# A change to a kernel

A Trainium2 kernel in Tile for eight cores. Each change is traced through the code before it is run; then its result is given, and at the end why.

## The inputs

From the reference program:

~~~python
kernel_name = 'mk_vit_tower_d1_tok_img256_e98e00'
~~~

The reference program's inputs, by name, type and shape, before any split over the cores:

~~~text
x: bfloat16 [4, 64, 512, 64]
L0_tok_W: bfloat16 [256, 1152]
L0_attn_Wq: bfloat16 [256, 256]
L0_attn_bq: bfloat16 [256]
L0_attn_Wk: bfloat16 [256, 256]
L0_attn_bk: bfloat16 [256]
L0_attn_Wv: bfloat16 [256, 256]
L0_attn_bv: bfloat16 [256]
L0_attn_decay: bfloat16 [256]
L0_attn_ln1_g: bfloat16 [256]
L0_attn_ln1_b: bfloat16 [256]
L0_attn_W1: bfloat16 [1024, 256]
L0_attn_b1: bfloat16 [1024]
L0_attn_W2: bfloat16 [256, 1024]
L0_attn_b2: bfloat16 [256]
L0_attn_ln2_g: bfloat16 [256]
L0_attn_ln2_b: bfloat16 [256]
L0_ffn_router_w: bfloat16 [8, 256]
L0_ffn_w1: bfloat16 [8, 256, 256]
L0_ffn_b1: bfloat16 [8, 256]
L0_ffn_w2: bfloat16 [8, 256, 256]
L0_ffn_b2: bfloat16 [8, 256]
~~~

## The kernel

This version passes the check below. Lines that stand in the diff are not repeated here, as marked.

~~~python
# ... lines 1 to 3 stand in the diff
BF = mybir.dt.bfloat16
F32 = mybir.dt.float32
ACTF = mybir.ActivationFunctionType
ALU = mybir.AluOpType
GROUPS = [list(range(8))]
EPS = 1e-5
NCH = 4
EVEN = [("r", 0), ("r", 2), ("r", 4), ("r", 6), ("r", 8), ("i", 2), ("i", 4), ("i", 6)]
ODD = [("r", 1), ("r", 3), ("r", 5), ("r", 7), ("i", 1), ("i", 3), ("i", 5), ("i", 7)]
def input_shard_spec():
# ... lines 14 to 30 stand in the diff
    x = ins["x"]
    pe, act, dve, pool, sp = nc.tensor, nc.scalar, nc.vector, nc.gpsimd, nc.sync
    import contextlib
    with contextlib.ExitStack() as es:
        const = es.enter_context(tc.sbuf_pool(name="const", bufs=1))
        work = es.enter_context(tc.sbuf_pool(name="work", bufs=2))
        small = es.enter_context(tc.sbuf_pool(name="small", bufs=4))
        ps_mm = es.enter_context(tc.psum_pool(name="ps_mm", bufs=3))
        ps_tr = es.enter_context(tc.psum_pool(name="ps_tr", bufs=2))
        ps_tk = es.enter_context(tc.psum_pool(name="ps_tk", bufs=3))
        early_cm = tc.sbuf_pool(name="early", bufs=1)
        early = early_cm.__enter__()
        def etile(shape, dt, name):
            return early.tile(shape, dt, name=name)
        def ctile(shape, dt, name):
# ... lines 46 to 54 stand in the diff
        xst = etile([128, 64, 4, 32], BF, "xst")
        xs = etile([128, 4, 4, 17, 32], BF, "xs")
        xv = x[0].rearrange("c (m h r) v -> h c m (r v)", h=2, r=4)
        for q in range(4):
            for h in range(2):
                (sp if h == 0 else act).dma_start(
                    out=xst[h * 64:(h + 1) * 64, q * 16:(q + 1) * 16].rearrange("c m r v -> c m (r v)"),
                    in_=xv[h, :, q * 16:(q + 1) * 16])
        xe = ctile([128, 32], BF, "xe")
        for h in range(2):
            pool.dma_start(out=xe[h * 64:(h + 1) * 64], in_=x[0, :, 511, :])
        wnat = {}
        for nm in ("Wk", "Wv", "Wq"):
            wnat[nm] = etile([128, 2, 256], BF, nm + "n")
            pool.dma_start(out=wnat[nm][:], in_=ins["L0_attn_" + nm].rearrange("(a p) k -> p a k", p=128))
        vrow = etile([48, 128], BF, "vrow")
        vecs = [("decay", "L0_attn_decay", 2), ("bq", "L0_attn_bq", 2), ("bk", "L0_attn_bk", 2),
                ("bv", "L0_attn_bv", 2), ("g1", "L0_attn_ln1_g", 2), ("be1", "L0_attn_ln1_b", 2),
                ("g2", "L0_attn_ln2_g", 2), ("be2", "L0_attn_ln2_b", 2), ("b1", "L0_attn_b1", 8),
                ("eb1", "L0_ffn_b1", 16)]
        vcol = {}
        row = 0
        for i, (nm, key, n) in enumerate(vecs):
            vcol[nm] = row
            src = ins[key]
            src = (src.rearrange("e f -> (e f)") if len(src.shape) == 2 else src).rearrange("(a p) -> a p", p=128)
            (sp if i % 2 else pool).dma_start(out=vrow[row:row + n, :], in_=src)
            row += n
        NV = row
        b2row = ctile([1, 256], BF, "b2row")
        sp.dma_start(out=b2row[:], in_=ins["L0_attn_b2"].rearrange("(o k) -> o k", o=1))
        eb2 = ctile([8, 256], BF, "eb2")
        sp.dma_start(out=eb2[:], in_=ins["L0_ffn_b2"][:, :])
        rwn = etile([8, 256], BF, "rwn")
        sp.dma_start(out=rwn[:], in_=ins["L0_ffn_router_w"][:, :])
        w1n = etile([128, 8, 256], BF, "w1n")
        sp.dma_start(out=w1n[:], in_=ins["L0_attn_W1"].rearrange("(a p) k -> p a k", p=128))
        w2n = etile([128, 2, 1024], BF, "w2n")
        sp.dma_start(out=w2n[:], in_=ins["L0_attn_W2"].rearrange("(a p) k -> p a k", p=128))
        ew1 = ctile([128, 8, 2, 256], BF, "ew1")
        ew2 = ctile([128, 8, 2, 256], BF, "ew2")
        sp.dma_start(out=ew1[:], in_=ins["L0_ffn_w1"].rearrange("e (a p) k -> p e a k", p=128))
# ... lines 97 to 116 stand in the diff
            if evac_n[0] % 2:
                act.copy(o, i)
            else:
                dve.tensor_copy(o, i)
        wT = etile([128, 8, 256], BF, "wT")
        wp = etile([128, 2, 16, 64], BF, "wp")
        wv = wtok[:].rearrange("p a (k c) -> p a k c", c=64)
        for a in range(2):
            dve.tensor_copy(wp[:, a, 0:5], wv[:, a, 0:9:2])
            dve.tensor_copy(wp[:, a, 5:8], wv[:, a, 11:16:2])
            dve.tensor_copy(wp[:, a, 8:12], wv[:, a, 1:8:2])
            dve.tensor_copy(wp[:, a, 12:16], wv[:, a, 10:17:2])
        for cp in range(4):
            pt = ps_tr.tile([128, 2, 256], BF, name="pt", tag="tr")
            for k in range(2):
                ch = cp * 2 + k
                for a in range(2):
                    pe.transpose(pt[:, k, a * 128:(a + 1) * 128],
                                 wp[:, a, 2 * ch:2 * ch + 2].rearrange("p t c -> p (t c)"), ident[:])
            evac(wT[:, cp * 2:cp * 2 + 2], pt[:])
        weff = etile([128, 4, 2, 256], BF, "weff")
        for rp in range(2):
            pA = ps_mm.tile([128, 2, 256], F32, name="pA", tag="mm")
            pB = ps_mm.tile([128, 2, 256], F32, name="pB", tag="mm")
            for k in range(2):
                r = rp * 2 + k
                for par, pp in ((0, pA), (1, pB)):
                    for c in range(4):
                        ch = par * 4 + c
                        pe.matmul(pp[:, k], lhsT=kmat[:, ch * 4 + r], rhs=wT[:, ch], start=c == 0, stop=c == 3)
            sA = work.tile([128, 2, 256], F32, name="sA", tag="sA")
            act.copy(sA[:], pA[:])
            dve.tensor_add(weff[:, rp * 2:rp * 2 + 2, 0], sA[:], pB[:])
            dve.tensor_sub(weff[:, rp * 2:rp * 2 + 2, 1], sA[:], pB[:])
        ptv = ps_tr.tile([128, 48], BF, name="ptv", tag="tr")
        pe.transpose(ptv[:, 0:NV], vrow[0:NV, :], ident[0:NV, 0:NV])
        vec = ctile([128, 48], F32, "vec")
        dve.tensor_copy(vec[:, 0:NV], ptv[:, 0:NV])
        def V(nm, i):
            return vec[:, vcol[nm] + i:vcol[nm] + i + 1]
        def transpose_w(dst, blocks):
            for b0 in range(0, len(blocks), 4):
                pt = ps_tr.tile([128, 4, 128], BF, name="pt", tag="tr")
                for k, s in enumerate(blocks[b0:b0 + 4]):
                    pe.transpose(pt[:, k], s, ident[:])
                evac(dst[:, b0:b0 + 4], pt[:])
        wT_qkv = {}
        for nm in ("Wk", "Wv", "Wq"):
            t = ctile([128, 4, 128], BF, nm + "T")
# ... lines 166 to 174 stand in the diff
        rwT = ctile([128, 2, 8], BF, "rwT")
        dve.tensor_copy(rwT[:], prw[:])
        dpow = ctile([128, 2, 2048], BF, "dpow")
        dec = ctile([128, 2, 512], F32, "dec")
        dlo = etile([128, 2, 64], F32, "dlo")
        dhi = etile([128, 2, 32], F32, "dhi")
        for m in range(2):
            dve.tensor_copy(dec[:, m], V("decay", m).to_broadcast([128, 512]))
            pool.tensor_copy(dlo[:, m, 0:1], V("decay", m))
            pool.memset(dhi[:, m, 0:1], 1.0)
            n = 1
            while n < 64:
                pool.tensor_scalar(dlo[:, m, n:2 * n], dlo[:, m, 0:n], dlo[:, m, n - 1:n], None, op0=ALU.mult)
                n *= 2
            pool.tensor_copy(dhi[:, m, 1:2], dlo[:, m, 63:64])
            n = 1
            while n < 32:
# ... lines 192 to 217 stand in the diff
                    pe.transpose(pt[:, i], src(i)[:, m * 128:(m + 1) * 128], ident[:])
                pv = pt[:].rearrange("p i (nl v) -> p i nl v", v=32) if perm else pt[:].rearrange("p a b -> p (a b)")
                if gname is None:
# ... lines 221 to 232 stand in the diff
                for k in range(2):
                    n_mm = 0
                    for s in range(2):
                        i = ip * 2 + k + s
                        lo = 4 * j + (1 if i == 4 else 0)
                        for r in range(4):
# ... lines 239 to 277 stand in the diff
        pe.transpose(pc[:], cend[:], ident_f[:])
        csend = ctile([2, 128], F32, "csend")
        dve.tensor_copy(csend[:], pc[:])
        cbuf = ctile([2, 9, 128], F32, "cbuf")
        crecv = ctile([2, 8, 128], F32, "crecv")
# ... lines 283 to 288 stand in the diff
        csel = ctile([2, 128], F32, "csel")
        odd = nc.vector.snap(pid % 2)
        slot = nc.vector.snap(pid * odd, min_val=0, max_val=7)
        dve.tensor_copy(csel[:], cbuf[:, bass.ds(slot, 1), :].rearrange("p o f -> p (o f)"))
        pc2 = ps_tr.tile([128, 2], F32, name="pc2", tag="tr")
# ... lines 294 to 348 stand in the diff
                for k2 in range(2):
                    i = ip * 2 + k2
                    for k in range(8):
                        pe.matmul(p[:, k2], lhsT=g1T[:, k, i * 128:(i + 1) * 128],
# ... lines 353 to 371 stand in the diff
            lg = small.tile([128, 4, 8], F32, name="lg", tag="lg")
            dve.tensor_copy(lg[:], pl[:])
            top = small.tile([128, 4, 8], F32, name="top", tag="top")
            for i in range(4):
                dve.max(top[:, i], lg[:, i])
            ex = small.tile([128, 4, 8], F32, name="ex", tag="ex")
# ... lines 378 to 392 stand in the diff
            dve.reciprocal(S2[:], S2[:])
# ... lines 394 to 431 stand in the diff
                                                     remote_sem=cc.sems[0], repeat="R p f -> S p R f")
                cc.wait_inc(cc.sems[0], inc, acquire=[every[:]])
            for b in range(4):
# ... lines 435 to 442 stand in the diff
~~~

## The check

Each version is built for the chip and then run in the instruction-level simulator with its race detector on. The run must end, and the outputs must be finite and agree with the reference within bounds. A version can fail by a data race, a semaphore race, a deadlock, NaN or inf, wrong values, a read of memory that it has not written, or a refusal by the build. The simulator fills memory that was never written with NaN and refuses most reads of bytes that still belong to an earlier tile. Tile gives a tile its slot at its first write; tiles of one tag take their slots in the order in which the code first writes them, while other ready work may be reordered; a deadlock over slots is found when the kernel is built.

## Change 1, to the kernel above

~~~diff
--- before.py
+++ after.py
@@ -1,3 +1,4 @@
+import ml_dtypes
 import numpy as np
 import concourse.bass as bass
 from concourse import mybir
@@ -14,17 +15,18 @@
     return {"x": (("core_a", "core_b"), None, None, "hbm")}
 def _col(item):
     return item[1] * 64 + (576 if item[0] == "i" else 0)
-def _dft_table():
-    t = np.zeros((128, 8, 4, 2), np.float32)
+def _dft_blocks():
+    t = np.zeros((2, 64, 8, 4, 2, 64), np.float32)
     items = EVEN + ODD
+    eye = np.eye(64, dtype=np.float32)
     for ch in range(8):
         for a in range(2):
             kind, f = items[2 * ch + a]
             for r in range(4):
                 for h in range(2):
                     th = 2 * np.pi * f * (h * 4 + r) / 16
-                    t[a * 64:(a + 1) * 64, ch, r, h] = (np.cos(th) if kind == "r" else -np.sin(th)) / 4
-    return t.reshape(128, 64)
+                    t[a, :, ch, r, h] = eye * ((np.cos(th) if kind == "r" else -np.sin(th)) / 4)
+    return t.reshape(128, 32 * 128).astype(ml_dtypes.bfloat16)
 def kernel(tc, ins, outs):
     nc = tc.nc
     out = outs[0]
@@ -46,9 +48,9 @@
             return const.tile(shape, dt, name=name)
         wtok = etile([128, 2, 1152], BF, "wtok")
         sp.dma_start(out=wtok[:], in_=ins["L0_tok_W"].rearrange("(a p) k -> p a k", p=128))
-        coef = etile([128, 64], F32, "coef")
-        coef_d = nc.inline_tensor(_dft_table(), name="dft_table")
-        act.dma_start(out=coef[:], in_=coef_d[:, :])
+        kmat = etile([128, 32, 128], BF, "kmat")
+        kmat_d = nc.inline_tensor(_dft_blocks(), name="dft_blocks")
+        act.dma_start(out=kmat[:].rearrange("p a b -> p (a b)"), in_=kmat_d[:, :])
         ident_d = nc.inline_tensor(np.eye(128, dtype=np.float32), name="ident_tab")
         ident_f = ctile([128, 128], F32, "ident_f")
         act.dma_start(out=ident_f[:], in_=ident_d[:, :])
@@ -97,20 +99,10 @@
         sp.dma_start(out=ew2[:], in_=ins["L0_ffn_w2"].rearrange("e (a p) k -> p e a k", p=128))
         ident = ctile([128, 128], BF, "ident")
         dve.tensor_copy(ident[:], ident_f[:])
-        stack = etile([128, 64], BF, "stack")
-        dve.tensor_add(stack[:], ident_f[:, 0:64], ident_f[:, 64:128])
-        kmat = etile([128, 32, 128], BF, "kmat")
-        for ch in range(8):
-            (dve if ch % 2 == 0 else pool).tensor_tensor(
-                out=kmat[:, ch * 4:(ch + 1) * 4].rearrange("p r (h c) -> p (r h) c", h=2),
-                in0=stack[:].unsqueeze(1).to_broadcast([128, 8, 64]),
-                in1=coef[:, ch * 8:(ch + 1) * 8].unsqueeze(2).to_broadcast([128, 8, 64]),
-                op=ALU.mult)
         ones = ctile([1, 128], BF, "ones")
         dve.memset(ones[:], 1.0)
         mhalf = ctile([128, 4], F32, "mhalf")
         dve.memset(mhalf[:], -0.5)
-        pool.tensor_copy(xs[:, :, 0, 16], xe[:].unsqueeze(1).to_broadcast([128, 4, 32]))
         evac_n = [0]
         def evac(o, i):
             evac_n[0] += 1
@@ -166,9 +158,7 @@
             transpose_w(t, [wnat[nm][:, m, k * 128:(k + 1) * 128] for k in range(2) for m in range(2)])
             wT_qkv[nm] = t
         w1T = ctile([128, 16, 128], BF, "w1T")
-        transpose_w(w1T, [w1n[:, m, k * 128:(k + 1) * 128] for k in range(2) for m in range(8)])
         w2T = ctile([128, 16, 128], BF, "w2T")
-        transpose_w(w2T, [w2n[:, m, k * 128:(k + 1) * 128] for k in range(8) for m in range(2)])
         prw = ps_tr.tile([128, 2, 8], BF, name="prw", tag="tr")
         for k in range(2):
             pe.transpose(prw[:, k], rwn[:, k * 128:(k + 1) * 128], ident[0:8, 0:8])
@@ -192,26 +182,26 @@
                 w = min(n, 31 - n)
                 pool.tensor_scalar(dhi[:, m, n + 1:n + 1 + w], dhi[:, m, 1:1 + w], dhi[:, m, n:n + 1], None, op0=ALU.mult)
                 n *= 2
-            pool.tensor_tensor(out=dpow[:, m].rearrange("p (v n) -> p v n", n=64),
-                               in0=dlo[:, m].unsqueeze(1).to_broadcast([128, 32, 64]),
-                               in1=dhi[:, m].unsqueeze(2).to_broadcast([128, 32, 64]), op=ALU.mult)
+            for j in range(NCH):
+                for i in range(4):
+                    pool.tensor_tensor(
+                        out=dpow[:, m, j * 512 + i * 128:j * 512 + (i + 1) * 128].rearrange("p (nl v) -> p nl v", nl=4),
+                        in0=dlo[:, m, 16 * j + i:16 * j + i + 13:4].unsqueeze(2).to_broadcast([128, 4, 32]),
+                        in1=dhi[:, m].unsqueeze(1).to_broadcast([128, 4, 32]), op=ALU.mult)
         hq = ctile([128, NCH, 4, 256], BF, "hq")
         rho = ctile([128, NCH, 4], F32, "rho")
         su1 = ctile([128, NCH, 4], F32, "su1")
         mu0 = ctile([128, NCH, 4], F32, "mu0")
         hT = ctile([128, 2, 2048], BF, "hT")
-        qT = ctile([128, 2, 2048], BF, "qT")
-        mem = ctile([128, 2, 2048], F32, "mem")
-        def stats(src, j, nm):
-            st = small.tile([128, 4, 6], F32, name="st", tag="st")
-            mv = small.tile([128, 4, 2], F32, name="mv", tag="mv")
-            for i in range(4):
-                dve.bn_stats(st[:, i], src(i))
-                dve.bn_aggr(mv[:, i], st[:, i])
-            return mv
+        qP = ctile([128, 2, 2048], BF, "qP")
+        qd = ctile([128, 2, 2048], BF, "qd")
+        rl = ctile([128, 2, 2048], BF, "rl")
+        mem = etile([128, 2, 2048], F32, "mem")
         def seq_view(t, m, j):
             return t[:, m].rearrange("p (v jj nl i) -> p jj i nl v", v=32, jj=4, nl=4)[:, j]
-        def to_feature(dst, src, gname, bname, dst_sl, perm=False):
+        def chunk_of(t, m, j):
+            return t[:, m, j * 512:(j + 1) * 512]
+        def to_feature(src, gname, bname, dst_sl, perm=False):
             for m in range(2):
                 pt = ps_tr.tile([128, 4, 128], BF, name="pt", tag="tr")
                 for i in range(4):
@@ -221,12 +211,30 @@
                     act.copy(dst_sl(m), pv)
                 else:
                     act.activation(dst_sl(m), pv, ACTF.Identity, bias=V(bname, m), scale=V(gname, m))
-        for j in range(NCH):
+        def stats(src, n=4):
+            st = small.tile([128, 4, 6], F32, name="st", tag="st")
+            mv = small.tile([128, 4, 2], F32, name="mv", tag="mv")
+            for i in range(n):
+                dve.bn_stats(st[:, i], src(i))
+            for i in range(n):
+                dve.bn_aggr(mv[:, i], st[:, i])
+            return mv
+        def rstd(mv, nm):
+            ve = small.tile([128, 4], F32, name="ve", tag="ve")
+            r = small.tile([128, 4], F32, name=nm, tag="rstd")
+            dve.tensor_scalar(ve[:], mv[:, :, 1], EPS, None, op0=ALU.add)
+            pool.tensor_tensor(out=r[:], in0=ve[:], in1=mhalf[:], op=ALU.pow)
+            return r
+        def tok(j):
             for i in range(4):
                 dve.tensor_copy(xs[:, :, i, 4 * j:4 * j + 4],
                                 xst[:, 16 * j + i:16 * j + i + 13:4].rearrange("p m r v -> p r m v"))
-        for j in range(NCH):
+            if j == 3:
+                dve.tensor_copy(xs[:, :, 0, 16], xe[:].unsqueeze(1).to_broadcast([128, 4, 32]))
+        def tok_mm(j):
             pts = []
+            st = small.tile([128, 4, 6], F32, name="st", tag="st")
+            mv = small.tile([128, 4, 2], F32, name="mv", tag="mv")
             for ip in range(2):
                 pt = ps_tk.tile([128, 2, 256], F32, name="ph", tag="tk")
                 pts.append(pt)
@@ -239,39 +247,66 @@
                             lhsT = xs[:, r, i % 4, lo:lo + 4].rearrange("p n v -> p (n v)")
                             pe.matmul(pt[:, k], lhsT=lhsT, rhs=weff[:, r, s], start=n_mm == 0, stop=n_mm == 7)
                             n_mm += 1
-            mv = stats(lambda i: pts[i // 2][:, i % 2], j, "a")
-            u1 = small.tile([128, 4], F32, name="u1", tag="u1")
-            ve = small.tile([128, 4], F32, name="ve", tag="ve")
-            r12 = small.tile([128, 4], F32, name="r12", tag="r12")
-            r1 = small.tile([128, 4], F32, name="r1", tag="r1")
-            dve.tensor_scalar(u1[:], mv[:, :, 1], 1.0 + EPS, EPS * EPS, op0=ALU.mult, op1=ALU.add)
-            dve.tensor_scalar(ve[:], mv[:, :, 1], EPS, None, op0=ALU.add)
+                for k in range(2):
+                    i = ip * 2 + k
+                    dve.bn_stats(st[:, i], pt[:, k])
+                    dve.bn_aggr(mv[:, i], st[:, i])
+            uv = small.tile([128, 2, 4], F32, name="uv", tag="uv")
+            rr = small.tile([128, 2, 4], F32, name="rr", tag="rr")
+            nmu = small.tile([128, 4], F32, name="nmu", tag="nmu")
+            dve.tensor_scalar(uv[:, 0], mv[:, :, 1], 1.0 + EPS, EPS * EPS, op0=ALU.mult, op1=ALU.add)
+            dve.tensor_scalar(uv[:, 1], mv[:, :, 1], EPS, None, op0=ALU.add)
+            pool.tensor_tensor(out=rr[:, 0], in0=uv[:, 0], in1=mhalf[:], op=ALU.pow)
+            pool.tensor_tensor(out=rr[:, 1], in0=uv[:, 1], in1=mhalf[:], op=ALU.pow)
             pool.tensor_copy(mu0[:, j], mv[:, :, 0])
-            pool.tensor_tensor(out=r12[:], in0=u1[:], in1=mhalf[:], op=ALU.pow)
-            pool.tensor_tensor(out=r1[:], in0=ve[:], in1=mhalf[:], op=ALU.pow)
-            dve.tensor_mul(su1[:, j], u1[:], r12[:])
-            dve.tensor_mul(rho[:, j], su1[:, j], r1[:])
-            for i in range(4):
-                dve.tensor_scalar(hq[:, j, i], pts[i // 2][:, i % 2], mv[:, i, 0:1], r12[:, i:i + 1],
-                                  op0=ALU.subtract, op1=ALU.mult)
-            to_feature(hT, lambda i: hq[:, j, i], "g1", "be1", lambda m: seq_view(hT, m, j), perm=True)
+            dve.scalar_tensor_tensor(nmu[:], mv[:, :, 0], -1.0, rr[:, 0], op0=ALU.mult, op1=ALU.mult)
+            for i in range(4):
+                act.activation(hq[:, j, i], pts[i // 2][:, i % 2], ACTF.Identity, bias=nmu[:, i:i + 1],
+                               scale=rr[:, 0, i:i + 1])
+            pool.tensor_tensor(out=su1[:, j], in0=uv[:, 0], in1=rr[:, 0], op=ALU.mult)
+            pool.tensor_tensor(out=rho[:, j], in0=su1[:, j], in1=rr[:, 1], op=ALU.mult)
+        def tok_t(j):
+            to_feature(lambda i: hq[:, j, i], "g1", "be1", lambda m: seq_view(hT, m, j), perm=True)
+        def proj_q(j):
+            for m in range(2):
+                pq = ps_mm.tile([128, 512], F32, name="pmm", tag="mm")
+                for k in range(2):
+                    pe.matmul(pq[:], lhsT=wT_qkv["Wq"][:, k * 2 + m], rhs=seq_view(hT, k, j), start=k == 0, stop=k == 1)
+                act.activation(chunk_of(qP, m, j), pq[:], ACTF.Identity, bias=V("bq", m))
+        def proj(nm, m, j):
+            p = ps_mm.tile([128, 512], F32, name="pmm", tag="mm")
+            for k in range(2):
+                pe.matmul(p[:], lhsT=wT_qkv[nm][:, k * 2 + m], rhs=hT[:, k, j * 512:(j + 1) * 512],
+                          start=k == 0, stop=k == 1)
+            return p
+        order = tc.manual_schedule(engines={mybir.EngineType.PE, mybir.EngineType.Activation, mybir.EngineType.DVE})
+        order.__enter__()
         for j in range(NCH):
-            def proj(nm, m):
-                p = ps_mm.tile([128, 512], F32, name="pmm", tag="mm")
-                for k in range(2):
-                    pe.matmul(p[:], lhsT=wT_qkv[nm][:, k * 2 + m], rhs=hT[:, k, j * 512:(j + 1) * 512],
-                              start=k == 0, stop=k == 1)
-                return p
+            tok(j)
+        tok_mm(0)
+        tok_mm(1)
+        tok_t(0)
+        tok_mm(2)
+        tok_t(1)
+        proj_q(0)
+        tok_mm(3)
+        tok_t(2)
+        proj_q(1)
+        transpose_w(w1T, [w1n[:, m, k * 128:(k + 1) * 128] for k in range(2) for m in range(8)])
+        tok_t(3)
+        for j in range(NCH):
             for m in range(2):
-                pk = proj("Wk", m)
+                pk = proj("Wk", m, j)
                 kT = work.tile([128, 512], BF, name="kT", tag="kT")
                 act.activation(kT[:], pk[:], ACTF.Identity, bias=V("bk", m))
-                pv = proj("Wv", m)
+                pv = proj("Wv", m, j)
                 kv = work.tile([128, 512], BF, name="kv", tag="kv")
                 dve.scalar_tensor_tensor(kv[:], pv[:], V("bv", m), kT[:], op0=ALU.add, op1=ALU.mult)
                 init = 0.0 if j == 0 else mem[:, m, j * 512 - 1:j * 512]
                 dve.tensor_tensor_scan(mem[:, m, j * 512:(j + 1) * 512], dec[:, m], kv[:], init,
                                        op0=ALU.mult, op1=ALU.add)
+        proj_q(2)
+        proj_q(3)
         pc = ps_tr.tile([2, 128], F32, name="pc", tag="tr")
         cend = small.tile([128, 2], F32, name="cend", tag="cend")
         dve.tensor_copy(cend[:], mem[:, :, 2047])
@@ -283,6 +318,15 @@
         with tc.collective(replica_groups=GROUPS, shared_outs=[crecv[:]], sems=1) as cc:
             inc = cc.remote_dma_broadcast_einops(crecv[:], csend[:], remote_sem=cc.sems[0], repeat="R p f -> S p R f")
             cc.wait_inc(cc.sems[0], inc, acquire=[crecv[:]])
+        transpose_w(w2T, [w2n[:, m, k * 128:(k + 1) * 128] for k in range(8) for m in range(2)])
+        def local_ret(j):
+            for m in range(2):
+                dve.tensor_mul(chunk_of(qd, m, j), chunk_of(qP, m, j), chunk_of(dpow, m, j))
+                (pool if j > 1 else dve).tensor_tensor(
+                    out=chunk_of(rl, m, j).rearrange("p (i nl v) -> p i nl v", i=4, nl=4), in0=seq_view(mem, m, j),
+                    in1=chunk_of(qP, m, j).rearrange("p (i nl v) -> p i nl v", i=4, nl=4), op=ALU.mult)
+        for j in range(NCH):
+            local_ret(j)
         dve.memset(cbuf[:, 0], 0.0)
         dve.tensor_copy(cbuf[:, 1:9], crecv[:])
         pid = nc.vector.partition_id()
@@ -294,55 +338,48 @@
         pe.transpose(pc2[:], csel[:], ident_f[0:2, 0:2])
         carry = ctile([128, 2], F32, "carry")
         dve.tensor_copy(carry[:], pc2[:])
-        for j in range(NCH):
-            for m in range(2):
-                pq = ps_mm.tile([128, 512], F32, name="pmm", tag="mm")
-                for k in range(2):
-                    pe.matmul(pq[:], lhsT=wT_qkv["Wq"][:, k * 2 + m], rhs=hT[:, k, j * 512:(j + 1) * 512],
-                              start=k == 0, stop=k == 1)
-                act.activation(qT[:, m, j * 512:(j + 1) * 512], pq[:], ACTF.Identity, bias=V("bq", m))
+        cdiag = ctile([128, 2, 128], BF, "cdiag")
+        for m in range(2):
+            dve.tensor_scalar(cdiag[:, m], ident[:], carry[:, m:m + 1], None, op0=ALU.mult)
         early_cm.__exit__(None, None, None)
         late = es.enter_context(tc.sbuf_pool(name="late", bufs=2, reuse_waits="tile"))
-        late1 = es.enter_context(tc.sbuf_pool(name="late1", bufs=1, reuse_waits="tile"))
-        def chunk_view(t, m, j):
-            return t[:, m].rearrange("p (v n) -> p v n", v=32)[:, :, 16 * j:16 * j + 16]
-        def stage1(j):
-            ret = late.tile([128, 2, 512], BF, name="ret", tag="ret")
-            for m in range(2):
-                mc = late.tile([128, 32, 16], F32, name="mc", tag="mc")
-                dve.scalar_tensor_tensor(mc[:], chunk_view(dpow, m, j), carry[:, m:m + 1], chunk_view(mem, m, j),
-                                         op0=ALU.mult, op1=ALU.add)
-                pool.tensor_tensor(out=ret[:, m].rearrange("p (i nl v) -> p i nl v", i=4, nl=4),
-                                   in0=mc[:].rearrange("p v (nl i) -> p i nl v", i=4),
-                                   in1=seq_view(qT, m, j), op=ALU.mult)
-            px = ps_tr.tile([128, 4, 256], BF, name="px", tag="tr")
-            for i in range(4):
-                for m in range(2):
-                    pe.transpose(px[:, i, m * 128:(m + 1) * 128], ret[:, m, i * 128:(i + 1) * 128], ident[:])
+        def stage1(j, res):
             xt = late.tile([128, 4, 256], BF, name="xt", tag="xt")
-            for i in range(4):
-                dve.scalar_tensor_tensor(xt[:, i], hq[:, j, i], rho[:, j, i:i + 1], px[:, i],
-                                         op0=ALU.mult, op1=ALU.add)
-            mv = stats(lambda i: xt[:, i], j, "b")
-            r2 = small.tile([128, 4], F32, name="r2", tag="r12")
-            ve = small.tile([128, 4], F32, name="ve", tag="ve")
-            dve.tensor_scalar(ve[:], mv[:, :, 1], EPS, None, op0=ALU.add)
-            pool.tensor_tensor(out=r2[:], in0=ve[:], in1=mhalf[:], op=ALU.pow)
-            h2 = late.tile([128, 4, 256], BF, name="h2", tag="h2")
-            xx = late1.tile([128, 4, 256], F32, name="xx", tag="xx")
-            for i in range(4):
-                dve.tensor_scalar(h2[:, i], xt[:, i], mv[:, i, 0:1], r2[:, i:i + 1], op0=ALU.subtract, op1=ALU.mult)
+            for ip in range(2):
+                px = ps_tk.tile([128, 2, 256], F32, name="px", tag="tk")
+                for k in range(2):
+                    lo = j * 512 + (ip * 2 + k) * 128
+                    for m in range(2):
+                        o = px[:, k, m * 128:(m + 1) * 128]
+                        pe.matmul(o, lhsT=rl[:, m, lo:lo + 128], rhs=ident[:], start=True, stop=False)
+                        pe.matmul(o, lhsT=qd[:, m, lo:lo + 128], rhs=cdiag[:, m], start=False, stop=True)
+                for k in range(2):
+                    i = ip * 2 + k
+                    dve.scalar_tensor_tensor(xt[:, i], hq[:, j, i], rho[:, j, i:i + 1], px[:, k],
+                                             op0=ALU.mult, op1=ALU.add)
+            mv = stats(lambda i: xt[:, i])
+            r2 = rstd(mv, "r2")
+            xx = late.tile([128, 4, 256], F32, name="xx", tag="xx")
+            for i in range(4):
                 pool.tensor_scalar(xx[:, i], hq[:, j, i], su1[:, j, i:i + 1], mu0[:, j, i:i + 1],
                                    op0=ALU.mult, op1=ALU.add)
             pool.tensor_tensor(out=xx[:], in0=xx[:], in1=xt[:], op=ALU.add)
+            yield
+            h2 = late.tile([128, 4, 256], BF, name="h2", tag="h2")
+            for i in range(4):
+                dve.tensor_scalar(h2[:, i], xt[:, i], mv[:, i, 0:1], r2[:, i:i + 1], op0=ALU.subtract, op1=ALU.mult)
+            yield
             h2T = late.tile([128, 2, 512], BF, name="h2T", tag="h2T")
-            to_feature(h2T, lambda i: h2[:, i], "g2", "be2", lambda m: h2T[:, m])
+            to_feature(lambda i: h2[:, i], "g2", "be2", lambda m: h2T[:, m])
+            yield
             g1T = late.tile([128, 8, 512], BF, name="g1T", tag="g1T")
             for f in range(8):
                 p = ps_mm.tile([128, 512], F32, name="pmm", tag="mm")
                 for k in range(2):
                     pe.matmul(p[:], lhsT=w1T[:, k * 8 + f], rhs=h2T[:, k], start=k == 0, stop=k == 1)
                 act.activation(g1T[:, f], p[:], ACTF.Relu, bias=V("b1", f))
+                if f % 4 == 3:
+                    yield
             h1 = late.tile([128, 4, 256], F32, name="h1", tag="h1")
             for ip in range(2):
                 p = ps_tk.tile([128, 2, 256], F32, name="ptk", tag="tk")
@@ -353,19 +390,21 @@
                                   rhs=w2T[:, 2 * k:2 * k + 2].rearrange("p a b -> p (a b)"), start=k == 0, stop=False)
                     pe.matmul(p[:, k2], lhsT=ones[:], rhs=b2row[:], start=False, stop=True)
                 dve.tensor_add(h1[:, ip * 2:ip * 2 + 2], p[:], xx[:, ip * 2:ip * 2 + 2])
-            mv = stats(lambda i: h1[:, i], j, "c")
-            r3 = small.tile([128, 4], F32, name="r3", tag="r12")
-            ve = small.tile([128, 4], F32, name="ve", tag="ve")
-            dve.tensor_scalar(ve[:], mv[:, :, 1], EPS, None, op0=ALU.add)
-            pool.tensor_tensor(out=r3[:], in0=ve[:], in1=mhalf[:], op=ALU.pow)
+                if ip == 0:
+                    yield
+            mv = stats(lambda i: h1[:, i])
+            r3 = rstd(mv, "r3")
+            yield
             mt = late.tile([128, 4, 256], BF, name="mt", tag="mt")
             for i in range(4):
                 dve.tensor_scalar(mt[:, i], h1[:, i], mv[:, i, 0:1], r3[:, i:i + 1], op0=ALU.subtract, op1=ALU.mult)
-            mT = late.tile([128, 2, 512], BF, name="mT", tag="mT")
-            to_feature(mT, lambda i: mt[:, i], None, None, lambda m: mT[:, m])
             acc = late.tile([128, 4, 256], F32, name="acc", tag="acc")
             pool.tensor_tensor(out=acc[:], in0=h1[:], in1=mt[:], op=ALU.add)
-            pl = ps_tk.tile([128, 4, 8], F32, name="pl", tag="tk")
+            yield
+            mT = late.tile([128, 2, 512], BF, name="mT", tag="mT")
+            to_feature(lambda i: mt[:, i], None, None, lambda m: mT[:, m])
+            yield
+            pl = ps_tr.tile([128, 4, 8], F32, name="pl", tag="tr")
             for i in range(4):
                 for k in range(2):
                     pe.matmul(pl[:, i], lhsT=mT[:, k, i * 128:(i + 1) * 128], rhs=rwT[:, k], start=k == 0, stop=k == 1)
@@ -378,15 +417,16 @@
             dve.tensor_tensor(out=ex[:], in0=lg[:], in1=top[:, :, 0:1].to_broadcast([128, 4, 8]), op=ALU.subtract)
             th = small.tile([128, 4, 8], F32, name="th", tag="th")
             act.activation(th[:], ex[:], ACTF.Tanh, scale=-0.5)
+            cw = small.tile([128, 4, 8], F32, name="cw", tag="cw")
+            dve.tensor_tensor(out=cw[:], in0=lg[:], in1=top[:, :, 1:2].to_broadcast([128, 4, 8]), op=ALU.is_ge)
+            yield
             dve.tensor_scalar(ex[:], th[:], 1.0, None, op0=ALU.add)
             dve.reciprocal(ex[:], ex[:])
             dve.tensor_scalar(th[:], th[:], -1.0, 1.0, op0=ALU.mult, op1=ALU.add)
             dve.tensor_mul(ex[:], ex[:], th[:])
             S = small.tile([128, 4], F32, name="S", tag="S")
             S2 = small.tile([128, 4], F32, name="S2", tag="S2")
-            cw = small.tile([128, 4, 8], F32, name="cw", tag="cw")
             dve.reduce_sum(S[:], ex[:], axis=mybir.AxisListType.X)
-            dve.tensor_tensor(out=cw[:], in0=lg[:], in1=top[:, :, 1:2].to_broadcast([128, 4, 8]), op=ALU.is_ge)
             dve.tensor_mul(cw[:], cw[:], ex[:])
             dve.reduce_sum(S2[:], cw[:], axis=mybir.AxisListType.X)
             dve.scalar_tensor_tensor(S2[:], S[:], 1e-12, S2[:], op0=ALU.mult, op1=ALU.max)
@@ -394,38 +434,48 @@
             dve.tensor_tensor(out=cw[:], in0=cw[:], in1=S2[:].unsqueeze(2).to_broadcast([128, 4, 8]), op=ALU.mult)
             cwb = small.tile([128, 4, 8], BF, name="cwb", tag="cwb")
             dve.tensor_copy(cwb[:], cw[:])
+            yield
             pcT = ps_tr.tile([8, 4, 128], BF, name="pcT", tag="tr")
             for i in range(4):
                 pe.transpose(pcT[:, i], cwb[:, i], ident[:])
             cT = small.tile([8, 4, 128], BF, name="cT", tag="cT")
             act.copy(cT[:], pcT[:])
+            yield
             for ip in range(2):
                 p = ps_tk.tile([128, 2, 256], F32, name="ptk", tag="tk")
                 for k2 in range(2):
                     pe.matmul(p[:, k2], lhsT=cT[:, ip * 2 + k2], rhs=eb2[:], start=True, stop=True)
                 dve.tensor_add(acc[:, ip * 2:ip * 2 + 2], p[:], acc[:, ip * 2:ip * 2 + 2])
-            return dict(mT=mT, cw=cw, acc=acc)
-        def moe(j, st):
-            mT, cw, acc = st["mT"], st["cw"], st["acc"]
+            res[j] = (mT, cw, acc)
+        def moe(j, res):
+            mT, cw, acc = res.pop(j)
             ob = late.tile([128, 4, 256], BF, name="ob", tag="ob")
-            for e in range(8):
-                gT = late.tile([128, 2, 512], BF, name="gT", tag="gT")
-                for f in range(2):
-                    p = ps_mm.tile([128, 512], F32, name="pmm", tag="mm")
-                    for k in range(2):
-                        pe.matmul(p[:], lhsT=ew1[:, e, k, f * 128:(f + 1) * 128], rhs=mT[:, k], start=k == 0, stop=k == 1)
-                    act.activation(gT[:, f], p[:], ACTF.Gelu, bias=V("eb1", e * 2 + f))
-                for ip in range(2):
-                    p = ps_tk.tile([128, 2, 256], F32, name="ptk", tag="tk")
-                    for k2 in range(2):
-                        i = ip * 2 + k2
+            gts = {}
+            for e in range(9):
+                if e < 8:
+                    gT = late.tile([128, 2, 512], BF, name="gT", tag="gT", bufs=3)
+                    gts[e] = gT
+                    for f in range(2):
+                        p = ps_mm.tile([128, 512], F32, name="pmm", tag="mm")
                         for k in range(2):
-                            pe.matmul(p[:, k2], lhsT=gT[:, k, i * 128:(i + 1) * 128], rhs=ew2[:, e, k], start=k == 0, stop=k == 1)
-                    for k2 in range(2):
-                        i = ip * 2 + k2
-                        dst = ob if e == 7 else acc
-                        dve.scalar_tensor_tensor(dst[:, i], p[:, k2], cw[:, i, e:e + 1], acc[:, i],
-                                                 op0=ALU.mult, op1=ALU.add)
+                            pe.matmul(p[:], lhsT=ew1[:, e, k, f * 128:(f + 1) * 128], rhs=mT[:, k], start=k == 0, stop=k == 1)
+                        act.activation(gT[:, f], p[:], ACTF.Gelu, bias=V("eb1", e * 2 + f))
+                    yield
+                if e > 0:
+                    gT = gts.pop(e - 1)
+                    for ip in range(2):
+                        p = ps_tk.tile([128, 2, 256], F32, name="ptk", tag="tk")
+                        for k2 in range(2):
+                            i = ip * 2 + k2
+                            for k in range(2):
+                                pe.matmul(p[:, k2], lhsT=gT[:, k, i * 128:(i + 1) * 128], rhs=ew2[:, e - 1, k],
+                                          start=k == 0, stop=k == 1)
+                        for k2 in range(2):
+                            i = ip * 2 + k2
+                            dst = ob if e == 8 else acc
+                            dve.scalar_tensor_tensor(dst[:, i], p[:, k2], cw[:, i, e - 1:e], acc[:, i],
+                                                     op0=ALU.mult, op1=ALU.add)
+                    yield
             every = late.tile([128, 8, 4 * 256], BF, name="every", tag="every", bufs=1)
             with tc.collective(replica_groups=GROUPS, shared_outs=[every[:]], sems=1) as cc:
                 inc = cc.remote_dma_broadcast_einops(every[:], ob[:].rearrange("p a b -> p (a b)"),
@@ -435,8 +485,22 @@
                 for hf in range(2):
                     ov = out[b].rearrange("(hf v c nl i) d -> hf c nl v (i d)", hf=2, v=32, c=NCH, nl=4)[hf, j]
                     sp.dma_start(out=ov, in_=every[:, 2 * b + hf])
-        states = {0: stage1(0)}
-        for j in range(NCH):
-            if j + 1 < NCH:
-                states[j + 1] = stage1(j + 1)
-            moe(j, states.pop(j))
+        def weave(a, na, b, nb):
+            done = 0
+            for k in range(na):
+                next(a, None)
+                while done * na < (k + 1) * nb:
+                    next(b, None)
+                    done += 1
+            for _ in a:
+                pass
+            for _ in b:
+                pass
+        res = {}
+        weave(stage1(0, res), 13, stage1(1, res), 13)
+        weave(moe(0, res), 16, stage1(2, res), 13)
+        weave(moe(1, res), 16, stage1(3, res), 13)
+        for j in (2, 3):
+            for _ in moe(j, res):
+                pass
+        order.__exit__(None, None, None)
~~~

### Trace

1. Hunks in order.
 - `_dft_blocks` builds a bf16 table [128, 4096]. `kmat` (early, 8192 B) is loaded from it by DMA; `coef` and `stack` go.
 - The `xs[:, :, 0, 16]` copy moves from Pool to DVE, into `tok(3)`. The `w1T` and `w2T` transposes move later.
 - `dpow` is re-laid per chunk. `qP`, `qd`, `rl` are new in const; `mem` moves to early.
 - `stats`, `rstd`, `tok`, `tok_mm`, `tok_t`, `proj_q` are new; `tc.manual_schedule` covers PE, Activation and DVE until the end.
 - `local_ret` and `cdiag` replace the `mc`/`ret` path; `px` moves to tag "tk", `pl` to "tr".
 - `stage1` and `moe` become generators, `gT` gets `bufs=3`, and `weave` interleaves them.

2. Is the DFT table equal to the old product? The old `kmat` entry was `stack[p,c]`, one where p%64 == c, times `coef[p, ch, r, h]`. The new `t[a, :, ch, r, h] = eye * (...)` has axes (a, p, ch, r, h, c), and its reshape gives 8·4·2·64 = 4096 columns, so index `ch*4+r` still selects 128 columns (h c). The values match.

3. Does `xs` slot 16 have a writer before its read? Only j = 3, i = 4 reads `lo = 13`, columns 13..16. `tok(3)` writes column 16 and the loop over `tok(j)` precedes `tok_mm(0)`. For j = 0, i = 4 reads columns 1..4, and column 4 comes from `tok(1)`, also earlier. Covered.

4. Is the new `dpow` layout consistent with `qP`? Chunk j holds (i nl v) with `dlo[16j+i+4nl]*dhi[v]`. At j = 3, i = 3 the slice is 51:64:4, four elements, inside 64. `proj_q` reads `seq_view(hT, k, j)` in the same (i nl v) order, and only bytes written by `tok_t(j)`. `proj` reads v = 8j..8j+7 of every chunk and follows `tok_t(3)`. The orders agree.

5. Is the retention algebra kept? Old: (dpow·carry + mem)·q, then transposed. New: `rl` transposed by `ident`, plus `qd` transposed times diagonal `cdiag`. Equal up to bf16 rounding. In the `px` bank each `o` runs start then accumulate back to back; the Trainium skill's PSUM page says a first matmul clears bits, not data, over the bank, and the earlier `o` is already finished. No partial sum is lost.

6. Space, per partition.
 - Const: 1600 (`xe`, `b2row`, `eb2`, `ident_f`) + 16384 + 720 + 3072 + 8192 + 32 + 8192 + 4096 + 8192 + 192 + 8192 (`hT`) + 24576 (`qP`, `qd`, `rl`) + 10248 (carry path) = 93688.
 - Early: 4608 + 8192 + 16384 + 17408 + 3072 + 256 + 512 + 8192 + 12288 + 768 + 16384 = 88064.
 - Work 8192, small about 8448. Total about 198392 B.
 - The skill's SBUF page leaves about 208 KiB, 212992 B, so roughly 14 KiB remains.
 - Late: two slots of 32768, `gT` 6144, `every` 16384, again 88064, the size early gave back. It fits.

7. Does `mem` in early outlive its pool? Its last readers are `cend` and `local_ret`, both before `early_cm.__exit__`; `w1n` and `w2n` are likewise read earlier. The late pool carries `reuse_waits="tile"`. No read comes later.

8. Token-phase slots under the fixed order: "tk" has three. `tok_mm(0)` holds two, and `tok_mm(1)` needs a fourth tile, freed by the `hq[:, 0, i]` activations. These stand before `tok_mm(1)` in the code, so every wait points backward. The first weave, `stage1(0)` with `stage1(1)`, holds two of each late tag that `stage1` makes, which is exactly `bufs=2`.

9. Does the second weave keep two live? When it starts, `res` holds `mT`, `cw`, `acc` of 0 and 1. `mT(1)` and `acc(1)` are needed by `moe(1)`, later. `stage1(2)` asks for a third `mT` and a third `acc` from tags of two slots. Only `mT(0)` and `acc(0)` can be released, after `moe(0)` has finished with them: `rhs=mT[:, k]` up to e = 7, `acc[:, i]` up to e = 8.

10. Positions. `moe` yields at 1 for e = 0, then 2e and 2e+1; e = 7's `ew1` matmuls run in its step 14, e = 8's sums in step 16. In `stage1`, part 8 writes `mt` and `acc`, part 9 writes `mT`, part 10 does `pl`. With `done * 16 < (k + 1) * 13`:
 - First trip, k = 0: 0 < 13, one part of `stage1(2)`.
 - Part 8 needs 112 < 13(k+1): after moe step 9.
 - Part 9 needs 128 < 13(k+1): after moe step 10, e = 5.
 - Part 10 needs 144 < 13(k+1): after moe step 12, e = 6.
 - Last trip, k = 15: `done` reaches 13.

11. Can the order bend? The matmuls of `pl` for chunk 2 come before e = 7's `ew1` matmuls on PE, and PE is in the manual schedule. `pl` reads `mT(2)`, written by `act.copy`. That first write needs the slot of `mT(0)`, which is free only after e = 7's matmuls on PE. PE thus waits for ACT, ACT for the slot, and the slot for a later PE instruction. A closed cycle.

12. Could another slot break it? `mT` carries no `bufs=` override; only `gT` (3) and `every` (1) do. `mT(1)` is still read by `moe(1)`, after this weave. A second cycle stands beside it: Pool's `acc(2)` write waits for `acc(0)`, whose last read is the DVE operation at e = 8, while DVE's `dve.add` into `acc(2)` in part 13 falls after step 16 and alone would be harmless. The `mT` cycle suffices. `ps_mm` with three tiles tightens it: e = 7, f = 1 also needs a Gelu queued behind the blocked copy.

13. Remaining: the skill's DMA page allows the bf16 table load from ACT without a cast. `pool.tensor_tensor` touches SBUF only, as GpSimd must. `proj_q` passes a three-free-dimension `rhs` to a flat 512-column output; the printed lines do not show how the builder checks that, and the element counts agree.

14. Weighing: arithmetic, coverage and space hold. The three-live `mT` in two slots under a fixed PE and ACT order is certain on every schedule and should be met when slots are assigned at build. Forecast: a slot deadlock in the second weave, `moe(0)` with `stage1(2)`.

Verdict before the run: it deadlocks (chance of passing: 6 in 100).

### Result

The version deadlocked.

~~~text
concourse.bass_interp.DeadlockException: Deadlock detected!
Tile acc_1570 (needed by I-1571, InstTensorTensor from kernel.py::402) is waiting for a slot of tag 'acc' (without tag= or offset=, a tile's tag is its name) of pool 'late' (bufs=2); all of that tag's slots are held by acc_1177, acc_1184.
Tile mT_1581 (needed by I-1587, InstTensorCopy from kernel.py::211) is waiting for a slot of tag 'mT' (without tag= or offset=, a tile's tag is its name) of pool 'late' (bufs=2); all of that tag's slots are held by mT_1186, mT_1199.
If the tiles on a line above must be live at the same time, raise bufs= for their tag or give some of them another tag.
Core 0, ins I-1593, InstTensorCopy from kernel.py::211 deadlocked waiting for instruction I-1587, InstTensorCopy from kernel.py::211 to start in instruction I-1593
Core 0, ins I-1612, InstActivation from kernel.py::462 deadlocked waiting for instruction I-1593, InstTensorCopy from kernel.py::211 to start in instruction I-1612
Core 0, ins I-1616, InstActivation from kernel.py::462 deadlocked waiting for instruction I-1612, InstActivation from kernel.py::462 to start in instruction I-1616
Core 0, ins I-1618, InstMatmult from kernel.py::410 deadlocked waiting for instruction I-1587, InstTensorCopy from kernel.py::211 to complete in instruction I-1618
Core 0, ins I-1619, InstMatmult from kernel.py::410 deadlocked waiting for instruction I-1593, InstTensorCopy from kernel.py::211 to complete in instruction I-1619
Core 0, ins I-1619, InstMatmult from kernel.py::410 deadlocked waiting for instruction I-1618, InstMatmult from kernel.py::410 to start in instruction I-1619
Core 0, ins I-1620, InstMatmult from kernel.py::410 deadlocked waiting for instruction I-1619, InstMatmult from kernel.py::410 to start in instruction I-1620
Core 0, ins I-1621, InstMatmult from kernel.py::410 deadlocked waiting for instruction
~~~

## Trying a fix

Step 11 found it: `mT_1581` wants a slot held by `mT_1186` and `mT_1199`; copy I-1587 holds matmul I-1618. `acc_1570` closes a cycle too, against step 12: 12·16 < 13·15 puts part 13 after moe step 15, before e = 8. Both tags need three slots.

~~~diff
--- before.py
+++ after.py
@@ -399,8 +399,8 @@
             for i in range(4):
                 dve.tensor_scalar(mt[:, i], h1[:, i], mv[:, i, 0:1], r3[:, i:i + 1], op0=ALU.subtract, op1=ALU.mult)
-            acc = late.tile([128, 4, 256], F32, name="acc", tag="acc")
+            acc = late.tile([128, 4, 256], F32, name="acc", tag="acc", bufs=3)
             pool.tensor_tensor(out=acc[:], in0=h1[:], in1=mt[:], op=ALU.add)
             yield
-            mT = late.tile([128, 2, 512], BF, name="mT", tag="mT")
+            mT = late.tile([128, 2, 512], BF, name="mT", tag="mT", bufs=3)
             to_feature(lambda i: mt[:, i], None, None, lambda m: mT[:, m])
             yield
~~~

Each later weave keeps three chunks' `mT` and `acc` live, and three slots hold them; `cw` already has four. The new slots cost 2048 + 4096 = 6144 B, so late becomes 94208 B and the total about 204536 B, under about 208 KiB. The other late tiles die inside `stage1`, and each PSUM tile is drained before its part yields. A fault hidden behind the deadlock, in values or in the collectives, remains the main risk. Chance of passing: 83 in 100.

The patched version passed the check.

The run confirms that the deadlock is gone with three slots for both tags, that the space suffices and that the values agree; it was not run on a chip. The patch cures the fault and adds no order. It gives up 6144 B and no part of the change. Neither `bufs=3` was tested alone. "The other late tiles die inside `stage1`" is false of `gT`, `ob` and `every`, which `moe` makes.

## Why change 1 failed

The rule comes from the message and the code: a new tile of a tag waits until one of the tag's `bufs` slots is free, and under `tc.manual_schedule` that release must not stand behind an instruction that waits for the new tile. Before the change `stage1(j + 2)` was written after `moe(j)`, so two tiles of `mT` and of `acc` sufficed.

On a chip. The build stops while the instructions are being ordered, so no program exists and nothing reaches a chip.

The trace in hindsight. The forecast was right. Step 11 decided it, with the placement worked out in step 10.

- Step 12, "falls after step 16 and alone would be harmless": false. Part 13 falls after step 15, as the try counts, so DVE's add into `acc(2)` precedes the last read of `acc(0)` and `acc` closes a cycle of its own. The patched version gives both tags a third slot.
- Step 10, "Last trip, k = 15: `done` reaches 13": false. It reaches 13 at k = 14; at k = 15 the test is 208 < 208.
- Step 1 counts `stats` among the new functions: false. The kernel before the change already had a `stats`, which the change rewrites.

The later pass settles the doubt over `proj_q` in step 13.

To carry over. When generators are interleaved under a fixed engine order, count for each tag how many tiles are alive at once across the woven parts, and where a tag has fewer slots than that, check that no instruction that must finish to release a slot stands, in its engine's fixed order, behind one that waits, directly or through other engines, for the tile that needs that slot.
